# A change to a kernel

A Trainium2 kernel in raw Bass. Each change is traced through the code before it is run; then its result is given, and at the end why.

## The inputs

From the reference program:

~~~python
kernel_name = 'mk_decoder_preln_d1_seqx_r4_682b52'
~~~

The reference program's inputs, by name, type and shape:

~~~text
x: float32 [8, 512, 256]
ctx_1024: float32 [8, 64, 256]
mask_BxSxS2_if1: int32 [8, 512, 64]
L0_attn_w_qkv: float32 [768, 256]
L0_attn_w_out: float32 [256, 256]
L0_xattn_Wq: float32 [256, 256]
L0_xattn_bq: float32 [256]
L0_xattn_Wk: float32 [256, 256]
L0_xattn_bk: float32 [256]
L0_xattn_Wv: float32 [256, 256]
L0_xattn_bv: float32 [256]
L0_xattn_Wo: float32 [256, 256]
L0_xattn_bo: float32 [256]
L0_ffn_Wqkv: float32 [768, 256]
L0_ffn_bqkv: float32 [768]
L0_ffn_Wo: float32 [256, 256]
L0_ffn_bo: float32 [256]
L0_ffn_g1: float32 [256]
L0_ffn_be1: float32 [256]
L0_ffn_g2: float32 [256]
L0_ffn_be2: float32 [256]
L0_ffn_Wg: float32 [8, 256]
L0_ffn_W1: float32 [8, 256, 1024]
L0_ffn_b1: float32 [8, 1024]
L0_ffn_W2: float32 [8, 1024, 256]
L0_ffn_b2: float32 [8, 256]
~~~

## The kernel

This version passes the check below. Parts that the changes do not touch are left out, as marked.

~~~python
from contextlib import ExitStack
from dataclasses import dataclass
from itertools import islice
import concourse.bass as bass
from concourse import mybir
F32 = mybir.dt.float32
BF16 = mybir.dt.bfloat16
I32 = mybir.dt.int32
U32 = mybir.dt.uint32
ALU = mybir.AluOpType
ACT = mybir.ActivationFunctionType
AX = mybir.AxisListType
P = 128
B, S, D = 8, 512, 256
KD = D // P
TILES = S // P
# ... lines 17 to 33 left out
class Signal:
    def __init__(self, ctx, nc, name, per, ahead=0):
        self.sem = ctx.enter_context(nc.semaphore(name))
        self.per, self.ahead = per, ahead
    def count(self, n, k):
        return n * self.per + (k + self.ahead)
    def next(self, n, k):
        return self.count(n, self.per + k)
# ... lines 42 to 89 left out
def attention_program(nc, t, mem, later_loads, x_in, group_loaded, x2_stored, waits_passed):
    ctx = ExitStack()
    with ctx:
# ... lines 93 to 172 left out
        consts_set = signal("consts_set", 0)
        later_loaded = signal("later_loaded", 0)
# ... lines 175 to 183 left out
        ln_done = signal("ln_done", TILES)
# ... lines 185 to 191 left out
        xT_ready = signal("xT_ready", KD)
# ... lines 193 to 306 left out
        with nc.Block() as block:
            @block.sync
            def _(sp):
                n_const = 0
                def const(dst, src):
                    nonlocal n_const
                    sp.dma_start(dst, src).then_inc(consts_loaded.sem, 16)
                    n_const += 1
                def load_x(m):
                    sp.dma_start(x_in[:, :, :], t["x"][m].rearrange("(c p) d -> p c d", p=P)).then_inc(x_loaded.sem, 16)
# ... lines 317 to 334 left out
                def store_part(dst, src, stored):
                    sp.dma_start(dst.rearrange("r h s -> h r s"), src).then_inc(stored.sem, 16)
                def stack_front(n, tile):
# ... lines 338 to 340 left out
                    for part, sig in enumerate((part_hi, part_mid, part_lo)):
                        for side, rows in enumerate((q_rows, k_rows)):
                            sp.wait_ge(sig.sem, sig.next(n, 2 * tile + side + 1))
# ... lines 344 to 358 left out
                def stack_shift(n):
                    sp.wait_ge(shiftT_ready.sem, shiftT_ready.next(n, 1))
# ... lines 361 to 384 left out
                def fill_rows(dst, count):
                    sp.dma_start(dst, filler[:, :].unsqueeze(1).broadcast_to([P, count, ROW])).then_inc(rows_filled.sem, 16)
                def iteration(n, last=False, ahead=True):
                    first = isinstance(n, int) and n == 0
                    copy_prefix(n)
                    if not first:
                        sp.wait_ge(ctxT_ready.sem, ctxT_ready.count(n, 0))
                    for rep in range(2):
                        sp.dma_start(ctx_in[rep * CTX:(rep + 1) * CTX, :], t["ctx"][n]).then_inc(ctx_loaded.sem, 16)
                    if ahead:
                        sp.wait_ge(ln_done.sem, ln_done.next(n, TILES))
                        load_x(n + 2)
                    if not first:
                        sp.wait_ge(x1_ready.sem, x1_ready.count(n, 2))
                    sp.dma_start(x_res[:, :, :], tiles_of(t["x"][n])).then_inc(xres_loaded.sem, 16)
                    if not first:
                        for tile in range(KD):
                            stack_context_queries(n, tile)
                    if not last:
                        stack_front(n, 0)
                    if not first:
                        stack_shift2(n)
                    if not first:
# ... lines 408 to 415 stand in the diff
                        fill_rows(t["sorted"][E * REGION:, :].rearrange("(p k) w -> p k w", p=P), SPARE_TILES)
                    if not last:
                        stack_shift(n)
                        stack_front(n, 1)
# ... lines 420 to 425 stand in the diff
                for tile in range(KD):
                    stack_front(-1, tile)
                stack_shift(-1)
                iteration(0)
                with sp.Fori(1, B - 2) as n:
                    iteration(n)
                iteration(B - 2, ahead=False)
                iteration(B - 1, last=True, ahead=False)
# ... lines 434 to 437 left out
                sp.wait_ge(ln_done.sem, ln_done.count(B, 0))
# ... lines 439 to 447 left out
                sp.wait_ge(later_loaded.sem, 16 * len(later_loads))
                sp.wait_ge(rows_filled.sem, 16 * (E + 1))
            @block.gpsimd
            def _(pool):
                nc.gpsimd.memset(half[:, :], -0.5).then_inc(consts_set.sem, 1)
                nc.gpsimd.memset(eps[:, :], EPS).then_inc(consts_set.sem, 1)
                def low_parts(n, tiles):
                    for j in tiles:
                        pool.wait_ge(part_mid.sem, part_mid.next(n, j + 1))
# ... lines 457 to 495 left out
                def iteration(n, cross=True, last=False, ahead=True):
                    front = not last
                    cut_group(n, 0)
                    if cross:
                        context_mask(n)
                        layernorm_rstd(nc, pool, moments2, veps2, eps[:, :], half[:, :], rstd2, ln2_moments, ln2_veps, ln2_rstd, n)
                    cut_group(n, 1, (0,))
                    if front:
                        low_parts(n, range(2))
                    cut_group(n, 1, (1, 2))
                    if cross:
                        context_query_low(n, 0)
                    cut_group(n, 1, (3,))
                    if cross:
                        context_query_low(n, 1)
                        output_bias(n)
                    if front:
                        low_parts(n, range(2, 4))
                    cut_group(n, 2)
                    cut_group(n, 3)
                    pool.wait_ge(k2_mid.sem, k2_mid.count(n, 1))
                    nc.gpsimd.tensor_tensor(k2_parts[:, 2, :, :], k2_rest[:, :, :], k2_parts[:, 1, :, :],
                                            ALU.subtract).then_inc(k2_lo.sem, 1)
                    if ahead:
                        ln_first(n + 2)
                pool.wait_ge(consts_set.sem, 2)
                ln_first(0)
                nc.gpsimd.memset(v_ones[:, :, :, HD:HD + 1], 1.0).then_inc(consts_set.sem, 1)
                nc.gpsimd.memset(v_ones[:, :, :, HD + 1:32], 0.0).then_inc(consts_set.sem, 1)
                for tile in (shift[0], shift[1], shift2):
                    nc.gpsimd.memset(tile[:, :, :], 0.0).then_inc(consts_set.sem, 1)
                pool.wait_ge(consts_loaded.sem, 16 * N_CONST)
                nc.gpsimd.tensor_scalar(b_q2s[:, :], b_q2[:, :], QK_SCALE, None, ALU.mult).then_inc(consts_set.sem, 1)
                for k in range(KD):
                    nc.gpsimd.tensor_scalar(w_q2[:, k, :].rearrange("p (t r h) -> p t h r", t=KD, r=HD),
                                            w_q2_raw[:, k, :].rearrange("p (t h r) -> p t h r", t=KD, r=HD),
                                            QK_SCALE, None, ALU.mult).then_inc(consts_set.sem, 1)
                nc.gpsimd.memset(filler[:, 0:D], 0.0).then_inc(consts_set.sem, 1)
                nc.gpsimd.memset(filler[:, D:ROW], NO_TOKEN).then_inc(consts_set.sem, 1)
# ... lines 535 to 543 left out
            def _(dve):
# ... lines 545 to 549 left out
                def split_rest(n, tiles):
                    for j in tiles:
                        ps = work_take(dve, n, PROJECTIONS[j])
                        dve.wait_ge(part_hi.sem, part_hi.next(n, j + 1))
# ... lines 554 to 685 left out
                def iteration(n, cross=True, last=False, ahead=True):
# ... lines 687 to 769 left out
                dve.wait_ge(consts_set.sem, 7)
# ... lines 771 to 775 left out
                dve.wait_ge(consts_set.sem, 10)
# ... lines 777 to 782 left out
            def _(act):
                def copy_out(n, name, sig, pieces):
                    ps = work_take(act, n, name)
                    for out, src in pieces(ps):
                        nc.scalar.activation(out, src, ACT.Copy).then_inc(sig.sem, 1)
                def features(n, k):
                    copy_out(n, f"xT{k}", xT_ready, lambda ps: [(xT[:, k, :], ps)])
# ... lines 790 to 793 left out
                def middle_part(n, j):
                    act.wait_ge(part_rest.sem, part_rest.next(n, j + 1))
                    nc.scalar.activation(parts[:, 1, j, :], rest[:, j, :], ACT.Copy).then_inc(part_mid.sem, 1)
                def shift_rows(n, name, out, sig):
                    ps = work_take(act, n, name)
                    nc.scalar.activation(out[:, :], ps.bitcast(BF16)[0:2 * HEADS, 0:S], ACT.Copy).then_inc(sig.sem, 1)
# ... lines 800 to 809 left out
                def group_sums(n, g):
# ... lines 811 to 813 left out
                    nc.scalar.activation(sums[:, g % 2, :], ps_out[:, g % 2, :], ACT.Copy).then_inc(sums_ready.sem, 1)
# ... lines 815 to 821 left out
                def take_cross(n, tile):
                    act.wait_ge(probs_used.sem, probs_used.count(n, user_cross(n, tile) + 1))
                    for side, out in ((1, rden), (0, oT2)):
                        nc.scalar.activation(out[:, tile, :], ps_out[:, side, :], ACT.Copy).then_inc(cross_taken.sem, 1)
# ... lines 826 to 839 left out
                def context_key_middle(n):
                    act.wait_ge(k2_left.sem, k2_left.count(n, KD))
                    nc.scalar.activation(k2_parts[:, 1, :, :], k2_rest[:, :, :], ACT.Copy).then_inc(k2_mid.sem, 1)
# ... lines 843 to 846 left out
                def context_query_middle(n, tile):
                    act.wait_ge(q2_left.sem, q2_left.count(n, tile + 1))
                    nc.scalar.activation(q2_parts[:, 1, tile, :], q2_rest[:, tile, :], ACT.Copy).then_inc(q2_mid.sem, 1)
# ... lines 850 to 880 left out
                def iteration(n, cross=True, last=False):
# ... lines 882 to 1003 left out
                act.wait_ge(ln_done.sem, ln_done.count(B, 0))
# ... lines 1005 to 1009 left out
            def _(pe):
                def keep_warm(bank, count):
                    for _ in range(count):
                        nc.tensor.matmul(bank, ident[:, :], mask_qk[:, :, :].rearrange("p a k -> p (a k)"), start=True, stop=True,
                                         skip_group_check=True)
                def features(n, k):
                    ps = work_claim(pe, n, f"xT{k}")
                    pe.wait_ge(ln_done.sem, ln_done.next(n, TILES))
                    for c in range(TILES):
                        mm = nc.tensor.transpose(ps[:, c * P:(c + 1) * P], xn[:, c, k * P:(k + 1) * P], identf[:, :])
                    mm.then_inc(work_full.sem, 1)
                def queries_or_keys(n, j, steps=range(KD)):
                    if j == 0:
                        pe.wait_ge(xT_ready.sem, xT_ready.next(n, KD))
# ... lines 1024 to 1041 left out
                def window_scores(n, h, f):
                    c, j = HALF_ORDER[f]
                    if f == 0:
                        loaded = rows_loaded[h]
                        pe.wait_ge(loaded.sem, (loaded.next if h == 0 else loaded.count)(n, 16 * 2 * PARTS))
                    ps = max_claim(n, early_max(n, f) if h == 0 else late_max(n, f))
                    if (c, j) == PREFIX_FILL:
                        for i, (c, k) in enumerate((c, k) for c in (2, 3) for k in range(HALF)):
                            mm = nc.tensor.matmul(ps[:, i * PREFIX:(i + 1) * PREFIX], q_rows[0:SPLIT_ROWS, HALF * h + k, c * P:(c + 1) * P],
                                                  k_rows[0:SPLIT_ROWS, HALF * h + k, 0:PREFIX], start=(i == 0), stop=True,
                                                  skip_group_check=True)
# ... lines 1053 to 1057 left out
                    if by_pe:
                        mask = mask_qk[:, 1, P:2 * P] if c == 0 else mask_qk[:, min(c, 2) - 1, :]
                        nc.tensor.matmul(ps.rearrange("p (h k) -> p h k", h=heads), ident[:, :],
                                         mask.unsqueeze(1).broadcast_to([P, heads, width]), start=True, stop=False,
                                         skip_group_check=True)
# ... lines 1063 to 1077 left out
                def window_shifted(n, g, j):
# ... lines 1079 to 1081 left out
                    if j < GROUP:
                        h = group_heads(g)[j]
                        for tiles in ((0, 1), (2, 3)):
                            ps = exp_claim(n, f)
                            if tiles[0] == 0:
                                nc.tensor.matmul(ps[:, P:2 * P], ident[:, :], mask_first[:, :], start=True, stop=False,
                                                 skip_group_check=True)
# ... lines 1089 to 1096 left out
                    nc.tensor.matmul(ps[:, 0:256], ident[:, :], mask_prefix[:, :], start=True, stop=False,
                                     skip_group_check=True)
# ... lines 1099 to 1147 left out
                def output(n, name, src, w, ready=None):
                    if ready and name[-1] == "0":
                        pe.wait_ge(ready.sem, ready.count(n, KD))
                    ps = work_claim(pe, *held(n, name))
                    i = int(name[-1])
                    for c in (2 * i, 2 * i + 1):
                        for tile in range(KD):
                            mm = nc.tensor.matmul(ps[:, (c % 2) * D:(c % 2 + 1) * D], src[:, tile, c * P:(c + 1) * P],
                                                  w[:, tile, :], start=(tile == 0 and c % 2 == 0),
                                                  stop=(tile == KD - 1), skip_group_check=True)
                    mm.then_inc(work_full.sem, 1)
# ... lines 1159 to 1164 left out
                def source_keys(n):
                    ps = work_claim(pe, n, "k2")
                    pe.wait_ge(ctxT_ready.sem, ctxT_ready.count(n, 1))
                    for tile in range(KD):
                        for k in range(KD):
                            mm = nc.tensor.matmul(ps[:, tile * CTX:(tile + 1) * CTX], w_k2[:, k, tile * P:(tile + 1) * P],
                                                  ctxT[:, k, 0, :], start=(tile == 0 and k == 0), stop=(k == KD - 1),
                                                  skip_group_check=True)
# ... lines 1173 to 1193 left out
                def context_scores(n, tile, query_tiles):
# ... lines 1195 to 1197 left out
                    for c in query_tiles:
# ... lines 1199 to 1205 left out
                        for j in range(8):
                            mm = nc.tensor.matmul(ps[:, j * CTX:(j + 1) * CTX], q2_rows[0:SPLIT_ROWS, 8 * tile + j, c * P:(c + 1) * P],
                                                  k2_rows[0:SPLIT_ROWS, 8 * tile + j, :], start=False, stop=True,
                                                  skip_group_check=True)
# ... lines 1210 to 1305 left out
                def iteration(n, cross=True, last=False):
# ... lines 1307 to 1479 left out
                def keep_ready(count):
                    for _ in range(count):
                        nc.tensor.matmul(ps_out[:, 0, :], zeros[:, 0:P], zeros[:, 0:S], start=True, stop=True,
                                         skip_group_check=True)
# ... lines 1484 to 1512 left out
E, DF = 8, 1024
# ... lines 1514 to 1516 left out
POS = 16
NGROUPS = S // (TILES * POS)
STEPS = B * S // P + E - 1
TABLE = STEPS + 2
CONSTS_SET = 5
# ... lines 1522 to 1533 stand in the diff
    shapes = {
        "identf": ([P, P], F32, "c_identity"), "ident": ([P, P], BF16, "c_identity16"),
        "before": ([P, P], BF16, "c_before"),
        "descending": ([P, E], F32, "c_descending"),
# ... lines 1538 to 1547 left out
    for name, (shape, dt, src) in shapes.items():
# ... lines 1549 to 1563 left out
class FirstSteps:
# ... lines 1565 to 1571 left out
    def take_weights(self, nc, act, keep, j, s):
        e = act.value_load(keep["expert_table"][0:1, bass.ds(j, 1)], min_val=0, max_val=E - 1)
        for k in range(KD):
            nc.scalar.activation(self.w1_now[:, s, k, :], keep["w1"][:, k, bass.ds(e * DF, DF)],
                                 ACT.Copy).then_inc(self.w1_ready.sem, 1)
# ... lines 1577 to 1581 left out
def mixing_program(nc, t, mem, consts, keep, ahead, x_in, group_loaded, x2_stored, waits_passed):
    ctx = ExitStack()
    with ctx:
# ... lines 1585 to 1610 left out
        gates = sb("m_gates", [P, KD, 3, E])
        gate_sums = sb("m_gate_sums", [P, 3, E])
        logit = sb("m_logit", [P, 4, TILES, E])
        w_o_back = ahead.w1_now[:, 0, 1, 0:KD * D].rearrange("p (j n) -> p j n", j=KD)
        ones = ahead.w1_now[:, 0, 1, KD * D:KD * D + P]
# ... lines 1616 to 1649 left out
        ps_heads, ps_scores, ps_work = mem["ps_ab"], mem["ps_c"], mem["ps_d"]
        consts_set = signal("m_consts_set", 0)
# ... lines 1652 to 1656 left out
        ln_done = signal("m_ln_done", TILES)
# ... lines 1658 to 1665 left out
        xT_ready = signal("m_xT_ready", KD)
# ... lines 1667 to 1680 left out
        gates_made = signal("m_gates_made", 0)
        gates_summed = signal("m_gates_summed", 0)
        gates_ready = signal("m_gates_ready", 0)
# ... lines 1684 to 1690 left out
        next_row_ready = route_signal("m_next_row_ready", 1, 1)
# ... lines 1692 to 1699 left out
        passed, pool_passed, _ = waits_passed
        def released(n, name):
            kind, k = name.rstrip("0123"), int(name[-1]) if name[-1] in "0123" else 0
# ... lines 1703 to 1718 stand in the diff
                pe.wait_ge(*released(n, order[j - 2]))
            elif n >= 0:
                pe.wait_ge(*released(n - 1, work_order(n - 1)[j - 2]))
# ... lines 1722 to 1725 left out
        def all_rows_written(eng):
            for sent in rows_sent:
                eng.wait_ge(sent.sem, sent.count(NGROUPS // 2, 0))
        def post_norm_parts(n):
            return (slice(0, 2), slice(2, TILES)) if isinstance(n, int) and n == NGROUPS else (slice(0, TILES),)
        with nc.Block() as block:
            @block.sync
            def _(sp):
                def load_x(m):
                    for s in range(B):
                        sp.dma_start(x_in[s:P:B, :, :],
                                     t["x2_groups"][m, s].rearrange("(c i) d -> i c d", i=POS)).then_inc(x_loaded.sem, 16)
                def load_expert(e):
                    for k in range(KD):
                        sp.dma_start(keep["w1"][:, k, bass.ds(e * DF, DF)],
# ... lines 1741 to 1759 stand in the diff
                for j in range(2):
                    ahead.load_row(t, sp, keep, j, j)
            @block.gpsimd
            def _(pool):
                nc.gpsimd.memset(half[:, :], -0.5).then_inc(consts_set.sem, 1)
                nc.gpsimd.memset(eps[:, :], EPS).then_inc(consts_set.sem, 1)
                nc.gpsimd.memset(ones16[:, :], 1.0).then_inc(consts_set.sem, 1)
                nc.gpsimd.memset(rows[:, :, :, D:ROW], 0.0).then_inc(consts_set.sem, 1)
                nc.gpsimd.memset(ones, 1.0).then_inc(gates_made.sem, 1)
                pool.wait_ge(consts_set.sem, 4)
                nc.gpsimd.tensor_scalar(b_qs[:, :], b_q[:, :], M_SCALE, None, ALU.mult).then_inc(consts_set.sem, 1)
# ... lines 1771 to 1782 left out
                def bias(n, half_):
                    pool.wait_ge(ln_done.sem, ln_done.count(n, TILES))
# ... lines 1785 to 1792 left out
                def logits(n, k, own):
                    wide = [P, own.stop - own.start, E]
                    pool.wait_ge(mixed_ready.sem, mixed_ready.count(n, own.stop))
                    nc.gpsimd.tensor_tensor(logit[:, 0, own, :], moments1[:, own, 0:1].broadcast_to(wide),
                                            gate_sums[:, 0:1, :].broadcast_to(wide), ALU.mult).then_inc(logit_steps.sem, 1)
# ... lines 1798 to 1823 left out
                def iteration(n, ahead=True, more=True):
                    if ahead:
                        for h in range(2):
                            if n > 0:
                                pool.wait_ge(mixed_ready.sem, mixed_ready.count(n, 2 * h + 2))
                            bias(n + 1, h)
                    if n > 0:
                        for k, own in enumerate(post_norm_parts(n)):
                            post_norm_rstd(n, k, own)
                            logits(n, k, own)
                    if more:
                        ln_first(n + 2)
                    if n > 0:
                        number_rows(n)
                ln_first(0)
                position_mask()
                pool.wait_ge(consts_set.sem, CONSTS_SET)
# ... lines 1841 to 1853 left out
                for sent in rows_sent:
                    pool.wait_ge(sent.sem, sent.count(NGROUPS // 2, 0))
            @block.vector
            def _(dve):
# ... lines 1858 to 1863 left out
                def ln_apply(m):
                    if m > 0:
                        dve.wait_ge(xnb_ready.sem, xnb_ready.count(m, 0))
                        dve.wait_ge(xT_ready.sem, xT_ready.count(m, 0))
# ... lines 1868 to 1900 left out
                def make_gates():
                    for k in range(KD):
                        scaled_by_norm = w_qkv[:, k, 3 * D:3 * D + E]
                        nc.vector.tensor_scalar(scaled_by_norm, w_g[:, k, :], g1_column[:, k:k + 1], None, ALU.mult).then_inc(gates_made.sem, 1)
                        nc.vector.tensor_scalar(gates[:, k, 0, :], w_g[:, k, :], g1_column[:, k:k + 1], None, ALU.mult).then_inc(gates_made.sem, 1)
                        nc.vector.tensor_scalar(gates[:, k, 1, :], w_g[:, k, :], be1_column[:, k:k + 1], None, ALU.mult).then_inc(gates_made.sem, 1)
                        nc.vector.tensor_scalar(gates[:, k, 2, :], w_g[:, k, :], g1_column[:, k:k + 1], b_o_column[:, k:k + 1],
                                                ALU.mult, ALU.mult).then_inc(gates_made.sem, 1)
                def keep_gate(n):
                    dve.wait_ge(v_ready.sem, v_ready.count(n, TILES))
                    if n == 0:
                        dve.wait_ge(gates_ready.sem, 3)
                    nc.vector.tensor_tensor(xnb[:, n % 2, :, D:GATED], v[:, :, D:GATED],
                                            gate_sums[:, 2:3, :].broadcast_to([P, TILES, E]), ALU.add).then_inc(gate_kept.sem, 1)
# ... lines 1915 to 1951 left out
                def slots(n, own, part, name):
                    wide = [P, own.stop - own.start, E]
                    bank = work_take(dve, n, name)
                    ps, totals = bank[:, 0:TILES * E].rearrange("p (c e) -> p c e", c=TILES), bank[:, TILES * E:(TILES + 1) * E]
                    dve.wait_ge(next_row_kept.sem, next_row_kept.count(n, part))
                    nc.vector.tensor_tensor(place[:, own, :], ps[:, own, :], next_row[:, 0, :].unsqueeze(1).broadcast_to(wide),
                                            ALU.add).then_inc(place_ready.sem, 1)
                    nc.vector.tensor_tensor(next_row[:, 1, :], totals, next_row[:, 0, :], ALU.add).then_inc(next_row_ready.sem, 1)
                    dve.wait_ge(place_ready.sem, place_ready.count(n, part + 1))
                    nc.vector.tensor_tensor(own_place[:, own, :], place[:, own, :], chosen[:, own, :],
                                            ALU.mult).then_inc(own_place_ready.sem, 1)
                    dve.wait_ge(own_place_ready.sem, own_place_ready.count(n, part + 1))
                    nc.vector.tensor_reduce(slot_f[:, own], own_place[:, own, :], AX.X, ALU.add).then_inc(slot_f_ready.sem, 1)
                    dve.wait_ge(slot_f_ready.sem, slot_f_ready.count(n, part + 1))
                    nc.vector.tensor_copy(slot[:, (n - 1) % 2, own], slot_f[:, own]).then_inc(slot_ready.sem, 1)
                    dve.wait_ge(next_row_ready.sem, next_row_ready.count(n, part + 1))
                    nc.vector.tensor_copy(next_row[:, 0, :], next_row[:, 1, :]).then_inc(next_row_kept.sem, 1)
                def iteration(n, more=True):
                    route = n > 0
                    shift_scores(n)
                    if n > 1:
                        slots(n - 1, whole, 0, "ranks")
                    if route:
                        mix(n, 0)
                    sum_up(n)
                    if route:
                        mix(n, 1)
                        mix(n, 2)
                    normalise(n)
                    if route:
                        mix(n, 3)
                    turn(n)
                    keep_gate(n)
                    if route:
                        post_norm_statistics(n, whole)
                    if more:
                        ln_statistics(n + 2)
                    if route:
                        post_norm_scale(n, whole)
                        post_norm_apply(n, 0, whole)
                        choose(n, whole, 0)
                    if more:
                        ln_apply(n + 2)
                def last_route(n):
                    first_half, second_half = post_norm_parts(n)
# ... lines 1997 to 2002 stand in the diff
                    for k, own in enumerate((first_half, second_half)):
                        choose(n, own, k)
                        slots(n, own, k, f"ranks{k}")
                def step_tables():
# ... lines 2007 to 2012 left out
                    dve.wait_ge(next_row_kept.sem, next_row_kept.count(NGROUPS, 2))
# ... lines 2014 to 2038 left out
                whole = slice(0, TILES)
                make_gates()
                ln_statistics(0)
                ln_apply(0)
                ln_statistics(1)
# ... lines 2044 to 2050 stand in the diff
            def _(act):
                def exps(n):
                    act.wait_ge(shifted_ready.sem, shifted_ready.count(n, 1))
                    nc.scalar.activation(probs[:, :, :, :], probs[:, :, :, :], ACT.Exp).then_inc(exp_done.sem, 1)
                def take_heads(n):
                    act.wait_ge(heads_full.sem, heads_full.count(n, 1))
                    for tile in range(KD):
                        ps = ps_heads[:, :, TILES * QUAD * tile:TILES * QUAD * (tile + 1)]
# ... lines 2059 to 2061 left out
                def features(n):
                    for k in range(KD):
                        ps = work_take(act, n, f"xT{k}")
                        nc.scalar.activation(xT[:, k, :], ps, ACT.Copy).then_inc(xT_ready.sem, 1)
# ... lines 2066 to 2074 left out
                                             bias=b_k[:, tile:tile + 1]).then_inc(k_ready.sem, 1)
                def values(n):
                    if n >= 0:
                        act.wait_ge(gate_kept.sem, gate_kept.count(n, 1))
# ... lines 2079 to 2092 stand in the diff
                        features(n)
                    exps(n)
                    if project:
                        queries(n)
                        keys(n)
# ... lines 2098 to 2113 stand in the diff
                act.wait_ge(tables.sem, TABLE_STEPS)
                act.wait_ge(weights_loaded.sem, WEIGHT_LOADS)
                ahead.take_weights(nc, act, keep, 0, 0)
            @block.tensor
            def _(pe):
                def features(n):
                    for k in range(KD):
                        ps = work_claim(pe, n, f"xT{k}")
                        for c in range(TILES):
                            if k == 0:
                                pe.wait_ge(ln_done.sem, ln_done.next(n, c + 1))
                            mm = nc.tensor.transpose(ps[:, c * P:(c + 1) * P], xn[:, c, k * P:(k + 1) * P], identf[:, :])
                        mm.then_inc(work_full.sem, 1)
                def query_or_key(n, j):
                    pe.wait_ge(xT_ready.sem, xT_ready.next(n, KD))
# ... lines 2129 to 2133 left out
                def projected_values(n):
                    for c in range(TILES):
                        ps = work_claim(pe, n, f"v{c}")
                        for k in range(KD):
# ... lines 2138 to 2153 stand in the diff
                            mm = nc.tensor.matmul(ps_heads[:, 1, k * E:(k + 1) * E], w_o_back[:, j, k * P:(k + 1) * P], gates[:, j, 0, :],
                                                  start=(k == 0 and j == 0), stop=(j == KD - 1), skip_group_check=True)
                    mm.then_inc(gates_summed.sem, 1)
                wide = mask_pos[:, :].unsqueeze(1).broadcast_to([P, BLOCKS // 2, QUAD])
                def keep_warm(count):
                    for _ in range(count):
                        nc.tensor.matmul(ps_scores[:, 0, :], ident[:, :], before[:, :].unsqueeze(1).broadcast_to([P, TILES, P]),
                                         start=True, stop=True, skip_group_check=True)
                def scores(n):
# ... lines 2163 to 2166 left out
                    for odd in range(2):
                        nc.tensor.matmul(ps_scores[:, odd, 0:BLOCKS // 2 * QUAD].rearrange("p (b k) -> p b k", k=QUAD), ident[:, :], wide,
                                         start=True, stop=False, skip_group_check=True)
                    for c in range(TILES):
                        for tile in range(KD):
                            block = QUAD * (KD * c + tile)
                            for odd in range(2):
                                dims = slice(MD * odd, MD * (odd + 1))
                                for r in range(QUADS):
                                    own = slice(c * P + QUAD * r, c * P + QUAD * (r + 1))
                                    mm = nc.tensor.matmul(ps_scores[QUAD * r:QUAD * (r + 1), odd, block:block + QUAD],
                                                          qT[dims, tile, own], kT[dims, tile, own],
                                                          start=False, stop=True, skip_group_check=True)
                    mm.then_inc(scores_full.sem, 1)
                def heads(n):
# ... lines 2182 to 2185 left out
                    for c in range(TILES):
                        for tile in range(KD):
                            for odd in range(2):
                                h = 2 * tile + odd
                                col = QUAD * (TILES * tile + c)
                                for r in range(QUADS):
                                    keys = slice(QUAD * r, QUAD * (r + 1))
                                    mm = nc.tensor.matmul(ps_heads[MD * odd:MD * (odd + 1), r, col:col + QUAD],
# ... lines 2194 to 2201 stand in the diff
                        for tile in range(KD):
                            mm = nc.tensor.matmul(ps[:, 0:GATED], oT[:, tile, c * P:(c + 1) * P], w_o[:, tile, :],
                                                  start=(tile == 0), stop=(tile == KD - 1), skip_group_check=True)
                        mm.then_inc(work_full.sem, 1)
                def ranks(n, own=slice(0, TILES), part=0, name="ranks"):
                    ps = work_claim(pe, n, name)
                    pe.wait_ge(chosen_ready.sem, chosen_ready.count(n, part + 1))
                    nc.tensor.matmul(ps[:, own.start * E:own.stop * E], before[:, :], chosen[:, own, :].rearrange("p c e -> p (c e)"),
                                     start=True, stop=False, skip_group_check=True)
                    for c in range(own.start, own.stop - 1):
                        later = own.stop - 1 - c
                        mm = nc.tensor.matmul(ps[:, (c + 1) * E:own.stop * E].rearrange("p (c e) -> p c e", e=E), ones16[:, :],
                                              chosen[:, c, :].unsqueeze(1).broadcast_to([P, later, E]), start=False,
                                              stop=True, skip_group_check=True)
                    for c in range(own.start, own.stop):
                        mm = nc.tensor.matmul(ps[:, TILES * E:(TILES + 1) * E], ones16[:, :], chosen[:, c, :], start=False,
                                              stop=True, skip_group_check=True)
                    mm.then_inc(work_full.sem, 1)
                def iteration(n, project=True, route=True):
                    if project:
                        features(n)
                    if route:
                        output(n)
                    if project:
                        for j in range(4):
                            query_or_key(n, j)
                    heads(n)
# ... lines 2229 to 2244 stand in the diff
                scores(0)
                iteration(0, route=False)
# ... lines 2247 to 2253 stand in the diff
                keep_warm(5)
                ranks(NGROUPS, slice(2, TILES), 1, "ranks1")
                keep_warm(36)
# ... lines 2257 to 2259 left out
def expert_program(nc, t, mem, identf, keep, ahead, waits_passed):
    ctx = ExitStack()
    with ctx:
# ... lines 2263 to 2289 left out
        consts_set = signal("e_consts_set", 0)
# ... lines 2291 to 2323 left out
        with nc.Block() as block:
            @block.sync
            def _(sp):
# ... lines 2327 to 2335 left out
                for dst, src in ((b2, "e_b2"), (be2, "e_be2"), (g2, "e_g2")):
                    sp.dma_start(dst[:, :], t[src].partition_broadcast(P)).then_inc(consts_loaded.sem, 16)
# ... lines 2338 to 2343 left out
            def _(pool):
                nc.gpsimd.memset(half[:, :], -0.5).then_inc(consts_set.sem, 1)
                nc.gpsimd.memset(eps[:, :], EPS).then_inc(consts_set.sem, 1)
                nc.gpsimd.memset(x_now[:, :, :], 0.0).then_inc(consts_set.sem, 1)
                wait_apart(pool, pool_passed, consts_set.sem, 3)
# ... lines 2349 to 2428 left out
            def _(act):
                def features(j, s):
                    act.wait_ge(yT_full.sem, yT_full.count(j, 1))
                    nc.scalar.activation(yT[:, s, :], ps_yT[:, s, 0:KD * P], ACT.Copy).then_inc(yT_ready.sem, 1)
# ... lines 2433 to 2441 left out
            def _(pe):
                def features(i, u):
                    await_row(pe, i, u)
                    for k in range(KD):
                        mm = nc.tensor.transpose(ps_yT[:, u % 2, k * P:(k + 1) * P], row[:, u % UNROLL, k * P:(k + 1) * P],
                                                 identf[:, :])
                    mm.then_inc(yT_full.sem, 1)
# ... lines 2449 to 2459 left out
                def output(i, u):
                    j, s = i * UNROLL + u, u % 2
                    e = expert_of(pe, j)
                    pe.wait_ge(hT_ready.sem, hT_ready.count(j, KF))
                    for f in range(KF):
                        mm = nc.tensor.matmul(ps_out[:, s, 0:D], hT[:, s, f, :], w2[:, bass.ds(e * KF * D + f * D, D)],
                                              start=(f == 0), stop=(f == KF - 1))
                    mm.then_inc(out_full.sem, 1)
# ... lines 2468 to 2479 left out
def decoder_block(nc, t):
# ... lines 2481 to 2484 left out
    with ExitStack() as ctx:
        ps_ab = ctx.enter_context(nc.psum_tensor("ps_ab", [P, 4, 512], F32))
        mem = {name: ctx.enter_context(nc.psum_tensor(name, [P, 2, 512], F32)) for name in ("ps_c", "ps_d")}
# ... lines 2488 to 2567 left out
~~~

## The check

Each version is built for the chip and then run in the instruction-level simulator with its race detector on. The run must end, and the outputs must be finite and agree with the reference within bounds. A version can fail by a data race, a semaphore race, a deadlock, NaN or inf, wrong values, a read of memory that it has not written, or a refusal by the build. The simulator fills memory that was never written with NaN and refuses most reads of bytes that still belong to an earlier tile. The race detector takes semaphore waits and drains, with what follows from them, as order. Queue order serves between TensorE's matmuls and transposes, except in the row-tile case below; on another engine it does not order a compute instruction's write after an earlier compute instruction's read, whatever the distance. It also counts as data races, when nothing orders them, two engines on one PSUM bank and 32-partition quadrant, reads included; two matmuls from different row tiles of one tiling mode into one bank and quadrant; and two Pool instructions in which different Q7 cores both read or both write the same 16 partitions, the cores being counted from each operand's start partition. A wait on an engine's compute instruction covers its earlier compute instructions. Most reads of SBUF or PSUM bytes last written under another tensor's name are refused, padding included.

## Change 1, to the kernel above

~~~diff
--- before.py
+++ after.py
@@ -408,8 +408,6 @@
                         sp.wait_ge(mask_ready.sem, mask_ready.count(n, 1))
                     sp.dma_start(mask_in[:, :, :], tiles_of(t["mask"][n])).then_inc(mask_loaded.sem, 16)
                     if first:
-                        for dst, src in later_loads:
-                            sp.dma_start(dst, src).then_inc(later_loaded.sem, 16)
                         sp.wait_ge(consts_set.sem, 12)
                     fill_rows(t["sorted"][0:E * REGION, :].rearrange("(e p k) w -> e p k w", e=E, p=P)[n], REGION // P)
                     if last:
@@ -420,6 +418,9 @@
                     if not first and not last:
                         store_x2(n)
                     split_context_keys(n)
+                    if last:
+                        for dst, src in later_loads:
+                            sp.dma_start(dst, src).then_inc(later_loaded.sem, 16)
                 sp.wait_ge(ln_done.sem, TILES)
                 load_x(1)
                 sp.wait_ge(w_qk_set.sem, KD)
@@ -1522,12 +1523,12 @@
 TABLE_STEPS = 14
 WEIGHT_LOADS = 16 * (2 + E * (KD + 1))
 ROUTE_FILLS = ["out0", "out1", "out2", "out3", "ranks"]
-HALVES_FILLS = ["out0", "out1", "out2", "out3", "ranks0", "ranks1"]
+HALVES_FILLS = ["out0", "out1", "ranks_held", "out2", "out3", "ranks0", "ranks1"]
 GATED = D + E
 PROJECT_FILLS = ["xT0", "xT1", "q0", "q1", "k0", "k1", "v0", "v1", "v2", "v3"]
 MIX_FILLS = ["xT0", "xT1", "out0", "out1", "out2", "out3", "q0", "q1", "k0", "k1", "v0", "v1", "v2", "v3", "ranks"]
 OPENING_FILLS = [f for f in MIX_FILLS if f not in ROUTE_FILLS]
-CLOSING_FILLS = [f for f in MIX_FILLS if f not in PROJECT_FILLS]
+CLOSING_FILLS = ["out0", "out1", "out2", "out3"]
 QUADS, QUAD = 4, 32
 BLOCKS = TILES * MH
 def mixing_constants(ctx, nc, t):
@@ -1703,16 +1704,21 @@
             sig, count = {
                 "xT": (xT_ready, KD + k + 1), "q": (q_ready, KD + k + 1), "k": (k_ready, KD + k + 1),
                 "v": (v_ready, TILES + k + 1), "out": (mixed_ready, k + 1), "ranks": (next_row_ready, k + 1),
+                "ranks_held": (next_row_ready, 0),
             }[kind]
             return sig.sem, sig.count(n, count)
         def work_order(n):
             special = {-1: PROJECT_FILLS, 0: OPENING_FILLS, NGROUPS - 1: CLOSING_FILLS, NGROUPS: HALVES_FILLS}
             return special.get(n, MIX_FILLS) if isinstance(n, int) else MIX_FILLS
         def work_filled(n, name):
+            if name == "ranks" and n == NGROUPS - 1:
+                n, name = NGROUPS, "ranks_held"
             return sum(len(work_order(m)) for m in range(-1, n)) + work_order(n).index(name) + 1
         def work_bank(n, name):
             return ps_work[:, (work_filled(n, name) + 1) % 2, :]
         def work_claim(pe, n, name):
+            if name == "ranks" and n == NGROUPS - 1:
+                n, name = NGROUPS, "ranks_held"
             order = work_order(n)
             j = order.index(name)
             if j >= 2:
@@ -1741,19 +1747,17 @@
                                      t["e_w1"][e, k * P:(k + 1) * P, :]).then_inc(weights_loaded.sem, 16)
                     sp.dma_start(keep["w2"][:, bass.ds(e * KF * D, KF * D)].rearrange("p (j d) -> p j d", j=KF),
                                  t["e_w2"][e].rearrange("(j p) d -> p j d", p=P)).then_inc(weights_loaded.sem, 16)
-                def iteration(n, more):
-                    if more:
-                        sp.wait_ge(ln_done.sem, ln_done.count(n, 3 * TILES))
-                        load_x(n + 3)
-                    load_expert(n)
                 sp.dma_start(keep["b1"][:, :], t["e_b1"]).then_inc(weights_loaded.sem, 16)
                 sp.dma_start(tile_rows[:, :], t["c_tile_rows"]).then_inc(weights_loaded.sem, 16)
                 sp.wait_ge(x2_stored.sem, x2_stored.count(B, 16))
-                for m in range(2):
-                    sp.wait_ge(ln_done.sem, ln_done.count(m, TILES))
-                    load_x(m + 1)
-                for n in range(NGROUPS):
-                    iteration(n, n < NGROUPS - 3)
+                sp.wait_ge(ln_done.sem, ln_done.count(0, TILES))
+                load_x(1)
+                for n in range(-1, NGROUPS - 1):
+                    sp.wait_ge(xT_ready.sem, xT_ready.next(n, KD))
+                    load_expert(n + 1)
+                    if n < NGROUPS - 3:
+                        sp.wait_ge(ln_done.sem, ln_done.count(n, 3 * TILES))
+                        load_x(n + 3)
                 sp.wait_ge(weights_loaded.sem, WEIGHT_LOADS)
                 sp.wait_ge(tables.sem, TABLE_STEPS)
                 all_rows_written(sp)
@@ -1997,6 +2001,8 @@
                     for k, own in enumerate((first_half, second_half)):
                         for c in range(own.start, own.stop):
                             mix(n, c)
+                        if k == 0:
+                            slots(n - 1, whole, 0, "ranks")
                         post_norm_statistics(n, own)
                         post_norm_scale(n, own)
                         post_norm_apply(n, k, own)
@@ -2044,7 +2050,6 @@
                 ln_apply(1)
                 for n in range(NGROUPS):
                     iteration(n, more=n < NGROUPS - 2)
-                slots(NGROUPS - 1, whole, 0, "ranks")
                 last_route(NGROUPS)
                 step_tables()
             @block.scalar
@@ -2079,14 +2084,16 @@
                     for c in range(TILES):
                         ps = work_take(act, n, f"v{c}")
                         nc.scalar.activation(v[:, c, :], ps[:, 0:GATED], ACT.Copy).then_inc(v_ready.sem, 1)
-                def take_gates():
+                def take_w_o_back():
                     act.wait_ge(gates_summed.sem, 1)
                     nc.scalar.activation(w_o_back[:, :, :], ps_heads[:, 0, :].rearrange("p (j n) -> p j n", j=KD),
                                          ACT.Copy).then_inc(gates_ready.sem, 1)
                     act.wait_ge(gates_summed.sem, 2)
+                    nc.scalar.activation(gate_sums[:, :, :], ps_heads[:, 2, 0:3 * E].rearrange("p (i e) -> p i e", i=3),
+                                         ACT.Copy).then_inc(gates_ready.sem, 1)
+                def take_gated_w_o():
+                    act.wait_ge(gates_summed.sem, 3)
                     nc.scalar.activation(w_o[:, :, D:GATED], ps_heads[:, 1, 0:KD * E].rearrange("p (k e) -> p k e", k=KD),
-                                         ACT.Copy).then_inc(gates_ready.sem, 1)
-                    nc.scalar.activation(gate_sums[:, :, :], ps_heads[:, 2, 0:3 * E].rearrange("p (i e) -> p i e", i=3),
                                          ACT.Copy).then_inc(gates_ready.sem, 1)
                 def iteration(n, project=True):
                     if project:
@@ -2098,16 +2105,17 @@
                     take_heads(n)
                     if project:
                         values(n)
+                take_w_o_back()
+                act.wait_ge(consts_set.sem, CONSTS_SET)
+                features(-1)
                 act.wait_ge(mask_made.sem, 3)
                 for r in range(QUADS):
                     own = slice(QUAD * r, QUAD * (r + 1))
                     nc.scalar.activation(mask_pos[own, :], own_position[own, :, :].rearrange("p i s -> p (i s)")[:, own],
                                          ACT.Copy).then_inc(mask_made.sem, 1)
-                take_gates()
-                act.wait_ge(consts_set.sem, CONSTS_SET)
-                features(-1)
                 queries(-1)
                 keys(-1)
+                take_gated_w_o()
                 values(-1)
                 for n in range(NGROUPS):
                     iteration(n, project=n < NGROUPS - 1)
@@ -2138,16 +2146,19 @@
                             mm = nc.tensor.matmul(ps[:, 0:GATED], xT[:, k, c * P:(c + 1) * P], w_qkv[:, k, 2 * D:2 * D + GATED],
                                                   start=(k == 0), stop=(k == KD - 1), skip_group_check=True)
                         mm.then_inc(work_full.sem, 1)
-                def gate_weights():
+                def turn_w_o():
                     for j in range(KD):
                         for k in range(KD):
                             mm = nc.tensor.transpose(ps_heads[:, 0, (KD * j + k) * P:(KD * j + k + 1) * P],
                                                      w_o[:, k, j * P:(j + 1) * P], identf[:, :])
                     mm.then_inc(gates_summed.sem, 1)
+                def gate_totals():
                     pe.wait_ge(gates_made.sem, 4 * KD + 1)
                     for k in range(KD):
-                        nc.tensor.matmul(ps_heads[:, 2, 0:3 * E], ones, gates[:, k, :, :].rearrange("p i e -> p (i e)"),
-                                         start=(k == 0), stop=(k == KD - 1), skip_group_check=True)
+                        mm = nc.tensor.matmul(ps_heads[:, 2, 0:3 * E], ones, gates[:, k, :, :].rearrange("p i e -> p (i e)"),
+                                              start=(k == 0), stop=(k == KD - 1), skip_group_check=True)
+                    mm.then_inc(gates_summed.sem, 1)
+                def gated_w_o():
                     pe.wait_ge(gates_ready.sem, 1)
                     for k in range(KD):
                         for j in range(KD):
@@ -2194,8 +2205,8 @@
                                                           v[keys, c, MD * h:MD * (h + 1)], probsT[keys, odd, KD * c + tile, :],
                                                           start=True, stop=True, skip_group_check=True)
                     mm.then_inc(heads_full.sem, 1)
-                def output(n):
-                    for c in range(TILES):
+                def output(n, tiles=range(TILES)):
+                    for c in tiles:
                         ps = work_claim(pe, n, f"out{c}")
                         if c == 0:
                             pe.wait_ge(oT_ready.sem, oT_ready.count(n, 0))
@@ -2229,16 +2240,17 @@
                     if project:
                         projected_values(n)
                         scores(n + 1)
-                    if route:
+                    if route and project:
                         ranks(n)
                 pe.sem_inc(next_row_ready.sem, 1)
                 pe.sem_inc(place_ready.sem, 1)
-                gate_weights()
+                turn_w_o()
+                gate_totals()
                 keep_warm(14)
                 features(-1)
                 for j in range(4):
                     query_or_key(-1, j)
-                pe.wait_ge(gates_made.sem, 4 * KD + 1)
+                gated_w_o()
                 projected_values(-1)
                 pe.wait_ge(mask_made.sem, 3 + QUADS)
                 pe.wait_ge(gates_ready.sem, 3)
@@ -2247,7 +2259,9 @@
                 for n in range(1, NGROUPS - 1):
                     iteration(n)
                 iteration(NGROUPS - 1, project=False)
-                output(NGROUPS)
+                output(NGROUPS, (0, 1))
+                ranks(NGROUPS - 1)
+                output(NGROUPS, (2, 3))
                 pe.wait_ge(shifted_ready.sem, shifted_ready.count(NGROUPS, 0))
                 keep_warm(32)
                 ranks(NGROUPS, slice(0, 2), 0, "ranks0")
~~~

### Trace

**1. Hunks in order.**
- Attention `sp`: the `later_loads` DMAs move from the first iteration to the end of the last.
- Fill lists: `CLOSING_FILLS` loses "ranks"; `HALVES_FILLS` gains "ranks_held" at index 2. This sets the `ps_work` bank parity.
- `work_filled` and `work_claim` map ("ranks", 7) to (8, "ranks_held"); `released` gains "ranks_held".
- Mixing `sp`: expert loads are paced by `xT_ready`; `load_x(2)` moves into the loop.
- DVE: `slots(7)` moves into `last_route`, after `mix(8,0)` and `mix(8,1)`.
- ACT: `take_gates` is split, the order of `gates_ready` increments changes, and `mask_pos` comes after `features(-1)`.
- PE: `gate_weights` is split in three, one `gates_made` wait is removed, and `ranks(7)` goes between outputs 1 and 2 of group 8.

**2. `later_loads`.** Could a reader start before the data lands? The final `sp.wait_ge(later_loaded.sem, 16 * len(later_loads))` remains after every iteration, and the last iteration issues the DMAs before it. Each is issued exactly once, in iteration B - 1. Any other wait on `later_loaded` lies in omitted lines. The printed lines show the wait intact.

**3. Fill order.** `NGROUPS` = 512/(4·16) = 8. For n = 7 PE claims out0 to out3: four fills, matching the new list. `ranks` is now under `if route and project`, so iterations 1 to 6 call it and 7 does not. For n = 8 PE runs `output(8,(0,1))`, `ranks(7)`, `output(8,(2,3))`, ranks0, ranks1: seven fills, list order. `work_full` therefore rises in the order `work_filled` counts.

**4. Claims for group 8.**
- out0 and out1 wait on `work_order(7)[-2]` and `[-1]`: out2 and out3 of group 7, `mixed_ready`.
- ranks_held (j = 2) waits on out0, `mixed_ready.count(8,1)`.
- out2 (j = 3) waits on out1.
- out3 (j = 4) waits on ranks_held. `"ranks_held".rstrip("0123")` is unchanged, its last character is not a digit, and the count is `next_row_ready.count(8, 0)`.
- ranks0 waits on out2; ranks1 on out3.

Does `count(8,0)` mean slots(7)? The signal has one step for each of the routed groups 1 to 7, plus the PE's initial `sem_inc`, so it equals `count(7,1)`, after slots(7). That increment is on the DVE read of `totals`, the second PSUM read; the read into `place` is earlier on DVE and is covered. Fills two apart share a bank, so out3 cannot meet slots(7) in its bank.

**5. DVE side.** In `last_route`, k = 0: mix(8,0), mix(8,1), slots(7), post-norm, then mix(8,2), mix(8,3). Is there a cycle? PE ranks(7) needs mix(8,0) and `chosen_ready` of 7, done in `iteration(7)`. out2 needs mix(8,1). slots(7) needs ranks(7); out3 needs slots(7); mix(8,3) needs out3. The chain is acyclic.
Pool: `iteration` does its `bias` calls before `number_rows`, so a `number_rows` that waits for slots(7) does not hold the bias for mix(8). `post_norm_rstd(8)` depends on DVE work after slots(7). No loop shows.

**6. Overwrites around the move.** `chosen` is read by ranks(7) and slots(7); `choose(8)` is in the second loop, after slots(7), which took the bank after `work_full`. `place`, `own_place`, `slot_f` and `next_row` keep their waits: slots(8) waits `next_row_kept.count(8, 0)`, which slots(7) raises last.
Removed neighbour: slots(7)'s self-waits no longer stand between `post_norm_apply(7)` and mix(8,0). If mix writes the tile that post-norm read, DVE queue order does not serve for a write after a read. `choose(7)` still stands between them and must run dependent steps, but its waits and the body of `mix` are left out. No printed line shows a conflict.

**7. Mixing `sp`.** `xT_ready.next(n, 2)` = 2(n+2): 2 at n = -1, 8 at n = 2, 16 at n = 6. Features run for -1 to 6, giving 16 increments, so the last wait is met. Experts 0 to 7 each load once. `ln_done.count(n, 12)` is 8 at n = -1 for `load_x(2)` and 28 at n = 4 for `load_x(7)`: the old thresholds. Could the `xT_ready` waits stall x loads? `ln_apply(m)` already waits `xT_ready.count(m, 0)`, so `ln_done` = 8 implies xT = 2; the new wait adds no dependency to the x loads.
`load_expert(0)` is now issued at `ln_done` 4 instead of 12. Could attention still use those bytes? `xT_ready` ≥ 2 shows that ACT, PE and, through `ln_done`, DVE have reached this program. The allocation of `keep` is omitted.

**8. Opening on ACT and PE.** ACT waits `gates_summed` 1 and 2; PE raises both before `features(-1)`, needing only `gates_made` ≥ 9 from `make_gates` (8) and the `ones` memset (1). ACT then runs `features(-1)`, the mask copies, `queries`, `keys`, and `take_gated_w_o` at `gates_summed` 3. PE raises the third after the q and k projections, needing `gates_ready` ≥ 1, given first by ACT. No cycle: q and k fills are freed by `queries` and `keys`, which precede `take_gated_w_o`.

**9. Data in the opening.** `gated_w_o` reads `w_o_back`, guarded by `gates_ready` 1, and `gates`, guarded by the earlier wait for 9 in `gate_totals`. That wait also covers the removed one before `projected_values(-1)`. It writes `ps_heads` bank 1; `take_w_o_back` reads bank 0 and bank 2, and `take_gated_w_o` reads bank 1 only after its wait for `gates_summed` 3. Only its first matmul clears bits; by the Trainium skill's PSUM page the other columns then overwrite once and accumulate.
`gate_sums` now comes second. The printed consumers, `keep_gate` and PE before `scores(0)`, wait for 3. That PE wait also precedes `heads(0)`, which rewrites all four banks, and `output(1)`, which reads the extended `w_o`.

**10. Mask.** ACT waits `mask_made` 3 after `features(-1)`; Pool's `position_mask` follows `ln_first(0)` and needs nothing from these ACT steps. PE still waits 3 + 4 before scores.

**11. Weighing.** No printed line leads to a race or cycle. The riskiest new access is out3 of group 8 overwriting the held ranks bank, closed by `"ranks_held": (next_row_ready, 0)`. Remaining doubt is the unseen bodies of `mix` and `choose`, and other `later_loaded` readers. The forecast is a pass.

Verdict before the run: it passes the check (chance of passing: 77 in 100).

### Result

The version passed the check.

## Why change 1 passed

A near version deadlocked:

~~~text
DeadlockException: Deadlock detected!
simulate(): machine quiescent with 21 timeline(s) still parked — deadlock:
  Core 0: PE waits for DVE, DVE waits for PE.
  The program has branches, so an instruction said to be still to come may never run.
  Core 0: PE is stuck at I-8371 (Matmult, kernel.py:2213): m_mixed_ready (Sem214) is 28 and must be >= 29. DVE I-6403 (TensorTensor, kernel.py:1903) would add 1, but comes 8 instructions after I-6389, where DVE is stuck; 3 more instructions would add to it.
[cut]
~~~

From that version to this one:

~~~diff
--- before.py
+++ after.py
@@ -1524,5 +1524,5 @@
 WEIGHT_LOADS = 16 * (2 + E * (KD + 1))
 ROUTE_FILLS = ["out0", "out1", "out2", "out3", "ranks"]
-HALVES_FILLS = ["out0", "out1", "out2", "out3", "ranks_held", "ranks0", "ranks1"]
+HALVES_FILLS = ["out0", "out1", "ranks_held", "out2", "out3", "ranks0", "ranks1"]
 GATED = D + E
 PROJECT_FILLS = ["xT0", "xT1", "q0", "q1", "k0", "k1", "v0", "v1", "v2", "v3"]
@@ -2002,4 +2002,6 @@
                         for c in range(own.start, own.stop):
                             mix(n, c)
+                        if k == 0:
+                            slots(n - 1, whole, 0, "ranks")
                         post_norm_statistics(n, own)
                         post_norm_scale(n, own)
@@ -2049,5 +2051,4 @@
                 for n in range(NGROUPS):
                     iteration(n, more=n < NGROUPS - 2)
-                slots(NGROUPS - 1, whole, 0, "ranks")
                 last_route(NGROUPS)
                 step_tables()
@@ -2205,6 +2206,6 @@
                                                           start=True, stop=True, skip_group_check=True)
                     mm.then_inc(heads_full.sem, 1)
-                def output(n):
-                    for c in range(TILES):
+                def output(n, tiles=range(TILES)):
+                    for c in tiles:
                         ps = work_claim(pe, n, f"out{c}")
                         if c == 0:
@@ -2259,6 +2260,7 @@
                     iteration(n)
                 iteration(NGROUPS - 1, project=False)
-                output(NGROUPS)
+                output(NGROUPS, (0, 1))
                 ranks(NGROUPS - 1)
+                output(NGROUPS, (2, 3))
                 pe.wait_ge(shifted_ready.sem, shifted_ready.count(NGROUPS, 0))
                 keep_warm(32)
~~~

Holding group 7's "ranks" back into group 8's fills could most easily close a PE–DVE cycle. The order `"out0", "out1", "ranks_held", "out2", "out3"`, kept alike on PE and DVE, prevents it.

Rule, from the code: the claim at index j ≥ 2 waits for the release of fill j - 2. "ranks_held" therefore waits only for mix(8,0), and out2 only for mix(8,1). DVE issues both mixes before `slots(n - 1, whole, 0, "ranks")`. out3 waits for slots(7), which by then has its fill.

In the near version DVE ran slots(7) before `last_route`, while PE ran all of `output(NGROUPS)` before `ranks(NGROUPS - 1)`. out2 sat at index 2 and needed out0's release. The message fits: `m_mixed_ready` is 28, which is 7 routed groups of 4, and PE needs 29, the first mix of group 8. The instruction that adds it comes 8 after I-6389, where DVE is stuck. I-6389 likely belongs to slots(7), waiting for ranks(7), queued on PE behind the stuck matmul.

Moving only DVE would not do (not run): at index 4 "ranks_held" would wait for mix(8,2), which DVE issues after slots(7).

On a chip. No chip run of this version is shown, and a pass in the simulator leaves that open.

The trace in hindsight. The forecast was right. Steps 4 and 5 decided it: they follow the claims of out0 to ranks1 and the mix–slots order, the very cycle of the near version. Their counts hold: out0 and out1 wait for 27 and 28, ranks_held for 29. Step 9 is false in "The printed consumers, `keep_gate` and PE before `scores(0)`": Pool's `logits` also reads `gate_sums`, and PE only waits there. It is closed all the same, since `logits` waits for `mixed_ready`, whose DVE producer follows `keep_gate(0)` and its wait for 3. Steps 2, 5, 6, 7 and 10 lean partly on left-out lines (other `later_loaded` readers, `number_rows`, `mix`, `choose`, `keep`, `position_mask`). The pass settles those doubts for the simulator only.

To carry over. When one ring fill is delayed past a group's end, write its place in the claim list, in the producer's queue and in the consumer's queue side by side, and check that each claim's j - 2 release is issued before any consumer step that waits for that fill.
